# A change to a kernel

A Trainium2 kernel in raw Bass. Each change is traced through the code before it is run; then its result is given, and at the end why.

## The inputs

The reference program's inputs, by name, type and shape:

~~~text
x: float32 [6250, 128]
src: int32 [206250]
dst: int32 [206250]
edge_attr_64: float32 [206250, 64]
edge_weight: float32 [206250]
L0_gnn_Wk: float32 [128, 128]
L0_gnn_bk: float32 [128]
L0_gnn_Wm: float32 [128, 128]
L0_gnn_bm: float32 [128]
L0_gnn_Wq: float32 [128, 128]
L0_gnn_bq: float32 [128]
L0_gnn_W1: float32 [128, 128]
L0_gnn_b1: float32 [128]
L0_gnn_gamma: float32 [128]
L0_gnn_beta: float32 [128]
L0_gnn_W2: float32 [128, 128]
L0_gnn_b2: float32 [128]
L1_gnn_Wq: float32 [128, 128]
L1_gnn_bq: float32 [128]
L1_gnn_Wk: float32 [128, 128]
L1_gnn_bk: float32 [128]
L1_gnn_Wv: float32 [128, 128]
L1_gnn_bv: float32 [128]
L1_gnn_We: float32 [64, 8]
L1_gnn_be: float32 [8]
L1_gnn_Wo: float32 [128, 128]
L1_gnn_bo: float32 [128]
L2_gnn_W: float32 [4, 128, 32]
L2_gnn_a_src: float32 [4, 32, 1]
L2_gnn_a_dst: float32 [4, 32, 1]
L3_gnn_W1: float32 [128, 128]
L3_gnn_b1: float32 [128]
L3_gnn_W2: float32 [128, 128]
L3_gnn_b2: float32 [128]
~~~

## The kernel

This version passes the check below. Parts that the changes do not touch are left out, as marked.

~~~python
from contextlib import ExitStack
import concourse.bass as bass
from concourse import mybir
F32 = mybir.dt.float32
I32 = mybir.dt.int32
I16 = mybir.dt.int16
BF16 = mybir.dt.bfloat16
ALU = mybir.AluOpType
ACT = mybir.ActivationFunctionType
AX = mybir.AxisListType
P = 128
N, D, E = 6250, 128, 206250
# ... lines 13 to 18 left out
T = 1612
EP = P * T
K = 13
IT = T // K
assert EP >= E and T % (2 * K) == 0
PADN = 6271
assert N <= PADN < NPAD
NN = PADN // P + 1
# ... lines 27 to 38 left out
class Seq:
# ... lines 40 to 44 left out
    def value(self, k):
        return self.base + k if self.i is None else self.i * self.per + (self.base + k)
    def wait(self):
        self.eng.wait_ge(self.sem, self.value(self.k))
# ... lines 49 to 60 left out
def graph_layers_kernel(nc, A, out):
    with ExitStack() as ctx:
        def sb(name, shape, dt=F32):
            return ctx.enter_context(nc.sbuf_tensor(name, shape, dt))
        sems = {}
        def S(name):
            if name not in sems:
                sems[name] = ctx.enter_context(nc.semaphore(name))
            return sems[name]
# ... lines 70 to 75 left out
        def dram(name, shape, dt=F32):
            return nc.dram_tensor(name, shape, dt).ap()
        psB = ctx.enter_context(nc.psum_tensor("psB", [P, 4, 512], F32))
# ... lines 79 to 82 left out
        near_ps = psB[:, :, :].rearrange("p a b -> p (a b)")
# ... lines 84 to 86 left out
        ident = sb("ident", [P, P])
        ones = sb("ones", [P, P])
        before = sb("before", [P, P])
        after = sb("after", [P, P])
# ... lines 91 to 110 left out
        oth_i = [sb(f"oth_i{o}", [P, T + 2 * K], I32) for o in range(2)]
        restart = [sb(f"restart{o}", [P, IT, K + 1], BF16) for o in range(2)]
        ew = sb("ew", [P, T])
        endix = [sb(f"endix{o}", [P, NB], I32) for o in range(2)]
        spos = [sb(f"spos{o}", [P, NB], I32) for o in range(2)]
# ... lines 116 to 121 stand in the diff
        region = sb("region", [P, 2 * K * (WS + D)])
        rows_s = [region[:, b * K * WS:(b + 1) * K * WS].rearrange("p (t w) -> p t w", w=WS) for b in range(2)]
        rows_d = [region[:, 2 * K * WS + b * K * D:2 * K * WS + (b + 1) * K * D].rearrange("p (t w) -> p t w", w=D) for b in range(2)]
        ix_s = [sb(f"ix_s{b}", [P, K], I32) for b in range(2)]
# ... lines 126 to 133 left out
        at = [0]
        def nb(g):
            return min(BPG, NN - g * BPG)
        def nb_like(g):
            return sum(nb(i) for i in range(g % 2, g, 2))
        def w_view(n):
            a = work[:, at[0]:at[0] + n]
            at[0] += n
            assert at[0] <= WORK
# ... lines 143 to 147 left out
        psrow = [w_view(K * 144) for _ in range(2)]
# ... lines 149 to 153 left out
        def spare(a, n):
            assert a + n <= NEAR_K
# ... lines 156 to 162 left out
        pcol_i = [sb(f"pcol_i{b}", [P, KE], I32) for b in range(2)]
# ... lines 164 to 166 left out
        eid_i = region[:, 2 * C:3 * C].bitcast(I32)
        HT = T // 2
        raw_src = region[:, 0:T].bitcast(I32)
        raw_dst = region[:, 2 * C:2 * C + T].bitcast(I32)
        same = region[:, 0:T]
        cmp_n = region[:, C:2 * C]
        seg_i = region[:, 3 * C:3 * C + T].bitcast(I32)
# ... lines 174 to 178 left out
        assert 2 * K * D <= H3_AT
        h3_all = region[:, H3_AT:].rearrange("p (j d) -> p j d", d=D)
        rows_3 = [region[:, b * K * D:(b + 1) * K * D].rearrange("p (t w) -> p t w", w=D) for b in range(2)]
        nid_i = sb("nid_i", [P, NB], I32)
        part_i = sb("part_i", [P, 8], I32)
        diag2 = sb("diag2", [P, 2, P])
        end_rows = [sb(f"end_rows{o}", [P, 2 * P]) for o in range(2)]
        ends_i = sb("ends_i", [P, 2], I32)
# ... lines 187 to 190 left out
        NB2 = IT // 2
        assert NB2 >= NB
        nt_c = [sb(f"nt_c{o}", [P, NB2 + 1]) for o in range(2)]
        nt_q = [sb(f"nt_q{o}", [P, NB]) for o in range(2)]
        nt_i = [sb(f"nt_i{o}", [P, NB2 + 1], I32) for o in range(2)]
# ... lines 196 to 213 left out
        next_i = sb("next_i", [P, 1], I32)
        flag_f = sb("flag_f", [P, 2])
        flag_i = sb("flag_i", [P, 1], I32)
# ... lines 217 to 221 left out
        tab_flat = tab[:, :, :].rearrange("p j w -> p (j w)")
        tab_m = [tab_flat[:, b * GN:(b + 1) * GN].rearrange("p (j d) -> p j d", d=D) for b in range(2)]
        src_rows = [work[:, 0:HT].bitcast(I16), work[:, HT:2 * HT].bitcast(I16), region[:, 2 * C + HT:2 * C + 2 * HT].bitcast(I16),
                    region[:, 3 * C + 2 * T:3 * C + 2 * T + HT].bitcast(I16), tab_flat[:, 0:HT].bitcast(I16)]
# ... lines 226 to 231 stand in the diff
        paya_dram = dram("payload_by_dst", [EP, PW])
        q0_t = dram("q0", [NN * P, D])
        k0_t = dram("k0", [NN * P, D])
        qm0_t = dram("qm0", [NN * P, 264])
        q1_t = dram("q1", [NN * P, D])
        kv1_t = dram("kv1", [NN * P, 2 * D])
# ... lines 238 to 243 stand in the diff
        edx_t = dram("start_ed2", [EP + NPAD, 4])
        class Pass:
            def __init__(self, name, H, dh, soft, tabs, tabd, near, W):
                self.name, self.H, self.dh, self.soft = name, H, dh, soft
                self.tabs, self.tabd, self.near, self.W = tabs, tabd, near, W
                self.o = 0 if name == "pB" else 1
                self.HF = near.shape[1] if near is not None else D
                self.made = 3 if near is not None else 2
                self.F = H * (dh + 1) if soft else D
                self.ps = dram(f"state_{name}", [EP + 1, W])
            def s(self, what):
# ... lines 255 to 260 stand in the diff
                hold = self.near is not None
                return {"free0": 1 + half, "free1": 1 + half, "prep": 3, "dotted": IT * hold, "steps": self.steps * IT,
                        "near_in0": 16 * half * hold, "near_in1": 16 * half * hold, "made": self.made * IT, "held": IT * hold,
                        "laid": 1 + IT, "carried": 1 + IT, "laid0": half, "laid1": half, "arg": exps, "decay": exps, "scanned": IT,
                        "sent0": 16 + 16 * half, "sent1": 16 + 16 * half, "ends_in0": 16 * nb_like(NG + 1 & ~1), "ends_in1": 16 * nb_like(NG | 1), "ends_ready": NG,
# ... lines 266 to 268 left out
            def base(self, what):
                return sum(q.total(what) for q in passes[:passes.index(self)])
            def on(self, what, value):
                return self.s(what), value + self.base(what)
        PB = Pass("pB", H0, 0, True, k0_t, q0_t, qxb_t, 12)
        PA = Pass("pA", H0, 32, False, qm0_t, k0_t, qxa_t, D)
        P1 = Pass("p1", H1, 16, True, kv1_t, q1_t, qxa_t, 144)
# ... lines 276 to 282 stand in the diff
            q.maxima_ps = near_ps[:, 0:1024] if q.early else psC
            q.turned_ps = near_ps[:, 1024:2048] if q.early else near_ps[:, 0:1024]
        few = PB.F * (K + 1)
        PB.zt, PB.prod = spare(0, D * (K + 1)), spare(1792, K * D).rearrange("p (t f) -> p t f", f=D)
        PB.bv, PB.abig, PB.st = [spare(8448 + i * few, few) for i in range(3)]
        PB.psrow = psrow_src
        PB.steps, PB.needs = 9, [("spread_out", 16 * NN)]
        PA.steps, PA.needs = 6, [("edges_ready", 1), ("qm_out", 16 * NG), ("spread_out", 32 * NN)]
        P1.steps, P1.needs = 8, [("j1_out0", 32 * (NG + 1 >> 1)), ("j1_out1", 32 * (NG >> 1))]
        P2.steps, P2.needs = 11, [("j2_out0", 32 * (NG + 1 >> 1)), ("j2_out1", 32 * (NG >> 1))]
        P3.steps, P3.needs = 3, [("j3_out", 16 * NG)]
        PB.started = [("spread_out", 16 * NN)]
        PA.started = [("spread_out", 32 * NN)]
        SCATTER = [16 * nb_like(NG + 1 & ~1), 16 * nb_like(NG | 1)]
        P1.started = [(f"scat_out{b}", SCATTER[b]) for b in range(2)]
        P2.started = [(f"scat_out{b}", 2 * SCATTER[b]) for b in range(2)]
# ... lines 299 to 303 left out
        def constants_pool(g):
            g.memset(ident[:, :], 0.0).then_inc(S("c_fill"), 1)
# ... lines 306 to 315 left out
            g.affine_select(out=ident[:, :], in_=ident[:, :], compare_op=ALU.not_equal, fill=1.0, base=0,
# ... lines 317 to 336 left out
        def zeros_chunk_sp(sp, i):
            c = 2 * K // 2
            sp.dma_start(qxa_t[0:EP, :].rearrange("(p r) w -> p (r w)", p=P)[:, bass.ds(i * (2 * K * D), 2 * K * D)].rearrange("p (r w) -> p r w", w=2 * D),
                         zero_t[:, 0:2 * D].unsqueeze(1).to_broadcast([P, c, 2 * D])).then_inc(S("zeroed_a"), 16)
        def padding_dve(v):
            nc.vector.memset(X.bitcast(I32), PADN).then_inc(S("padded"), 1)
            nc.vector.memset(Y.bitcast(I32), PADN).then_inc(S("padded"), 1)
            nc.vector.memset(xsb[:, N // P:NB, :], 0.0).then_inc(S("padded"), 1)
            nc.vector.memset(next_i[:, :], PADN).then_inc(S("padded"), 1)
            nc.vector.memset(eps_t[:, :], EPS).then_inc(S("padded"), 1)
            nc.vector.memset(ctz[:, :], 0.0).then_inc(S("dummies"), 1)
            for o in range(2):
                nc.vector.memset(oth_i[o][:, T:T + 2 * K], 0).then_inc(S("dummies"), 1)
# ... lines 350 to 355 left out
            nc.vector.memset(seg_i[PAD_ROW:P, PAD_COL:T], PADN).then_inc(S("dummies"), 1)
            nc.vector.memset(oth_i[1][PAD_ROW:P, PAD_COL:T], PADN).then_inc(S("dummies"), 1)
# ... lines 358 to 377 left out
        def loads_sp(sp):
# ... lines 379 to 382 left out
            def row(name):
# ... lines 384 to 386 left out
            with nc.allow_non_contiguous_dma(reason="the edge after each partition's run"):
                sp.dma_start(next_i[0:full - 1, :], A["dst"][0:full * C].rearrange("(p c) -> p c", c=C)[1:full, 0:1]).then_inc(S("ends_in"), 16)
                sp.dma_start(next_i[full - 1:full, :], A["dst"][full * C:full * C + 1].rearrange("(p c) -> p c", p=1)).then_inc(S("ends_in"), 16)
            for name, dst in (("src", X), ("dst", Y)):
                d = dst.bitcast(I32)
# ... lines 392 to 396 left out
            for j, nm in enumerate("kqm"):
                load(wcat0[:, j * D:(j + 1) * D], A["L0_gnn_W" + nm])
                load(bcat0[:, j * D:(j + 1) * D], row("L0_gnn_b" + nm).to_broadcast([P, D]))
            for j, nm in enumerate("qkv"):
                load(wcat1[:, j * D:(j + 1) * D], A["L1_gnn_W" + nm])
                load(bcat1[:, j * D:(j + 1) * D], row("L1_gnn_b" + nm).to_broadcast([P, D]))
            load(w1_0[:, :], A["L0_gnn_W1"])
            load(w2_0[:, :], A["L0_gnn_W2"])
            load(b2_0[:, :], row("L0_gnn_b2").to_broadcast([P, D]))
            with nc.allow_non_contiguous_dma(reason="a column of 128 values"):
# ... lines 407 to 411 left out
            with nc.allow_non_contiguous_dma(reason="a column of 8 values, repeated"):
                load(be_col[:, :], A["L1_gnn_be"].rearrange("(a h) -> a h", a=1).to_broadcast([P // 8, 8]).unsqueeze(2))
            load(wo_1[:, :], A["L1_gnn_Wo"])
            load(bo_1[:, :], row("L1_gnn_bo").to_broadcast([P, D]))
            load(w_2[:, 0:D].rearrange("i (h o) -> i h o", h=H2), A["L2_gnn_W"].rearrange("h i o -> i h o"))
            for j, nm in enumerate(("src", "dst")):
                load(avec[:, j, :], A["L2_gnn_a_" + nm].rearrange("(a h) o b -> a (h o b)", a=1).to_broadcast([P, D]))
                load(w3raw[:, j, :], A[f"L3_gnn_W{j + 1}"])
                load(b3[:, j, :], row(f"L3_gnn_b{j + 1}").to_broadcast([P, D]))
            assert n[0] == NLOADS, n[0]
            for q in passes:
                sp.dma_start(q.ps[EP:EP + 1, :], ctz[:, 0:q.W]).then_inc(S("dummy_rows"), 16)
            edges_in(sp, (("dst", seg_i), ("src", oth_i[1])), S("edges_in"))
        NLOADS = 6 + 6 + 3 + 3 + 3 + 2 + 1 + 6
        NDUMMY = 5
        def keys_dve(v):
# ... lines 428 to 430 left out
            srcs, dsts = X.bitcast(I32), Y.bitcast(I32)
            kb, ka = keyin[0].bitcast(I32), keyin[1].bitcast(I32)
# ... lines 433 to 458 left out
        def unsorted(eng):
            eng.wait_ge(S("keys_made"), 3)
            return eng.value_load(flag_i[0:1, 0:1], min_val=0, max_val=1)
# ... lines 462 to 472 left out
        SORT_STEPS = sum(4 + 2 * (k - 1) for k in range(1, LOGC))
# ... lines 474 to 499 left out
        def sort_dve(v, o):
# ... lines 501 to 513 left out
            def flip_signed(to, a, uppers, j):
                (t0, t1), ((lo0, _), (lo1, _)) = pairs_by_sign(to, j), pairs_by_sign(a, j)
                (_, hi0), (_, hi1) = pairs_by_sign(uppers, j)
# ... lines 517 to 568 left out
            assert q.k == SORT_STEPS, (q.k, SORT_STEPS)
            assert b.cur is SORTED_AT
# ... lines 571 to 573 left out
        def sort_act(act, o, lp):
            for back in range(2):
                turn = 2 * (lp - 1) + back
                for h in range(2):
# ... lines 578 to 582 left out
                    nc.scalar.copy(to, a).then_inc(S("sort_uppers"), 1)
# ... lines 584 to 612 left out
        def norm_dve(v, nm, g, q=None):
# ... lines 614 to 642 left out
        def take_dve(v, nm, ncol, g):
            n, b = nb(g), g % 2
            v.wait_ge(*proj_on(nm, "mm", g + 1))
            if g > 1:
                v.wait_ge(S(f"{nm}_out{b}"), 32 * (g // 2))
                v.wait_ge(S(f"scat_out{b}"), SCATTERED.index(nm) * SCATTER[b] + 16 * nb_like(g))
# ... lines 649 to 667 left out
        def proj_act(act, nm, g):
# ... lines 669 to 671 left out
            nc.scalar.copy(hT[:, 1, 0:nb(g) * P], psA[:, 0:nb(g) * P]).then_inc(S("proj_ht"), 1)
# ... lines 673 to 708 left out
        def proj0_sort_act(act):
# ... lines 710 to 713 left out
            for g in range(NG):
# ... lines 715 to 717 left out
                nc.scalar.copy(hT[:, 0, :], psB[:, 3, :]).then_inc(S("ht0"), 1)
# ... lines 719 to 730 left out
                nc.scalar.copy(tab_m[g % 2][:, 0:n, :], psB[:, 2, 0:n * D].rearrange("p (j d) -> p j d", d=D)).then_inc(S("tab0"), 1)
# ... lines 732 to 783 left out
        def dst_act(act, again):
# ... lines 785 to 813 left out
            did(nc.scalar.copy(nt_i[1][:, 0:NN], nt_q[1][:, 0:NN]))
            assert steps[0] == base + DST_STEPS, steps
        def dst_pe(pe, again):
# ... lines 817 to 819 left out
            nc.tensor.matmul(psB[:, 0, 0:2 * P], ones[:, :], diag2[:, :, :].rearrange("p a b -> p (a b)"), start=True, stop=True).then_inc(S("dst_rows"), 1)
        def dst_pool(g_, again):
# ... lines 822 to 824 left out
            for j in range(NN):
                if j >= 4:
                    g_.wait_ge(S("nt_counted"), again * NN + j - 3)
                g_.indirect_dma_start(dst_rows[j % 4], None, keyrow_t[1], bass.IndirectOffsetOnAxis(ap=nt_i[1][:, j:j + 1], axis=0))\
# ... lines 829 to 836 left out
        def again_sp(sp):
            sp.wait_ge(S("nt_counted"), NN)
            sp.dma_start(raw_dst, sorted_dram[1, 0:EP].bitcast(I32).rearrange("(p t) -> p t", t=T)).then_inc(S("raw_in"), 16)
            sp.wait_ge(S("raw_in"), 16)
        def again_dve(v):
# ... lines 842 to 846 left out
            q.do(nc.vector.tensor_scalar(oth_i[1][:, 0:T], raw_dst, 0x3FFFF, 0, ALU.bitwise_and, ALU.bitwise_or))
# ... lines 848 to 858 left out
        def src_sp(sp):
            sp.wait_ge(S("sort_out"), 16)
            sp.dma_start(raw_src, sorted_dram[0, 0:EP].bitcast(I32).rearrange("(p t) -> p t", t=T)).then_inc(S("raw_in"), 16)
# ... lines 862 to 882 left out
        def src_pool(g_):
# ... lines 884 to 886 left out
            for g in range(NG + ROWS_LEAD):
                if g < NG:
                    for j in range(g * BPG, g * BPG + nb(g)):
# ... lines 890 to 894 left out
                        g_.indirect_dma_start(src_rows[j % 5], None, keyrow_t[0], bass.IndirectOffsetOnAxis(ap=nt_i[0][:, j:j + 1], axis=0))\
# ... lines 896 to 898 left out
                if g >= ROWS_LEAD:
                    k = g - ROWS_LEAD
                    g_.wait_ge(S("nodes_ready"), k + 1)
                    for j in range(k * BPG, k * BPG + nb(k)):
                        g_.indirect_dma_start(qxb_t, bass.IndirectOffsetOnAxis(ap=spos[0][:, j:j + 1], axis=0), near_qk[:, 0, j, :], None).then_inc(S("spread_out"), 16)
        def spread_dst_pool(g_):
            g_.wait_ge(S("zeroed_a"), 16 * (IT // 2))
            for j in range(NN):
                g_.indirect_dma_start(qxa_t, bass.IndirectOffsetOnAxis(ap=spos[1][:, j:j + 1], axis=0), near_qk[:, 1, j, :], None).then_inc(S("spread_out"), 16)
# ... lines 908 to 923 left out
        def src_dve(v):
# ... lines 925 to 934 left out
            for h in range(2):
                q.did(nc.vector.tensor_scalar(diag2[:, h, :], ident[:, :], ends_f[:, h:h + 1], None, ALU.mult))
# ... lines 937 to 953 left out
            def rest_of_keys():
                q.did(nc.vector.tensor_copy(head_i[0][:, :], seg_i[:, 0:1]))
                q.did(nc.vector.tensor_scalar(oth_i[0][:, 0:T], raw_src, 0x1FFF, 0, ALU.bitwise_and, ALU.bitwise_or))
# ... lines 957 to 988 left out
        def payload_in(sp, c):
# ... lines 990 to 999 left out
            for j, (a, z, k) in enumerate(parts):
# ... lines 1001 to 1004 left out
                sp.dma_start(attrs[b][a:z, 0:k, :], A["edge_attr_64"][bass.ds(r, n), :].rearrange("(p t) w -> p t w", t=k)).then_inc(done, 16)
                sp.dma_start(pcol_i[b][a:z, 0:k], A["src"][bass.ds(r, n)].rearrange("(p t) -> p t", t=k)).then_inc(done, 16)
                sp.dma_start(pcol_f[b][a:z, 0:k], A["edge_weight"][bass.ds(r, n)].rearrange("(p t) -> p t", t=k)).then_inc(done, 16)
        def payload_out(sp, c):
            sp.wait_ge(S("pay_made"), c + 1)
            for t in (pay_dram, paya_dram):
                sp.dma_start(t[bass.ds(c * (P * KE), P * KE), :].rearrange("(p t) w -> p (t w)", t=KE), pays[c % 2][:, 0:KE, :].rearrange("p t w -> p (t w)")).then_inc(S(f"pay_out{c % 2}"), 16)
        PAY_AT = KE // 2 * P
        pay_ps = sum_ps[:, PAY_AT:PAY_AT + PT * P].rearrange("p (k r) -> p k r", r=P)
        def payload_pe(pe):
            def back(c):
                pe.wait_ge(S("pay_copied"), 2 * c + 2)
                for k in range(PT):
                    ins = nc.tensor.transpose(pay_ps[:, k, :], payT[:, k, :], ident[:, :])
                ins.then_inc(S("pay_mm"), 1)
            pe.wait_ge(*PB.on("prep", 3))
            for c in range(NPAY):
# ... lines 1022 to 1024 left out
                for u in range(KE // 2):
                    ins = nc.tensor.transpose(sum_ps[:, u * P:(u + 1) * P],
                                              attrs[c % 2][:, 2 * u:2 * u + 2, :].rearrange("p a w -> p (a w)"), ident[:, :])
# ... lines 1028 to 1040 left out
        def payload_act(act, c):
            if c < NPAY:
                act.wait_ge(S("attr_tr"), c + 1)
            if c:
                act.wait_ge(S("pay_mm"), 2 * c)
                nc.scalar.copy(pays[(c - 1) % 2][:, :, 2:10].rearrange("p (k t) w -> p k t w", k=PT),
# ... lines 1047 to 1051 left out
            nc.scalar.copy(attrT[:, :, :].rearrange("p a b -> p (a b)"), sum_ps[:, 0:PAY_AT])\
# ... lines 1053 to 1055 left out
            nc.scalar.copy(pays[b][:, 0:KE, 0:1].rearrange("p t w -> p (t w)"), pcol_i[b][:, :]).then_inc(S("pay_cols"), 1)
            nc.scalar.copy(pays[b][:, 0:KE, 1:2].rearrange("p t w -> p (t w)"), pcol_f[b][:, :]).then_inc(S("pay_cols"), 1)
            act.wait_ge(S("pay_cols"), c * 2 + 2)
            act.sem_inc(S("attr_free"), 1)
        def paysort_pool(g_):
            for b in range(2):
                g_.wait_ge(S(f"pay_out{b}"), 16 * NPAY)
            with g_.Fori(0, IT // 2) as i:
                for b in range(2):
# ... lines 1065 to 1067 left out
                    g_.tensor_copy(ix_s[b][:, :], oth_i[1][:, bass.ds(i * (2 * K) + b * K, K)]).then_inc(S(f"paya_ix{b}"), 1)
                    g_.wait_ge(S(f"paya_ix{b}"), i + 1)
                    g_.sem_inc(S("pool_go"), 1)
                    for k in range(K):
                        g_.indirect_dma_start(pay[b][:, k, :], None, pay_dram, bass.IndirectOffsetOnAxis(ap=ix_s[b][:, k:k + 1], axis=0))\
                          .then_inc(S(f"paya_in{b}"), 16)
        def paysort_dve(v):
            for b in range(2):
                v.sem_inc(S(f"paya_cols{b}"), 1)
            with v.Fori(0, IT // 2) as i:
                for b in range(2):
                    v.wait_ge(S(f"paya_in{b}"), i * (16 * K) + 16 * K)
                    cols = bass.ds(i * (2 * K) + b * K, K)
                    nc.vector.tensor_copy(oth_i[1][:, cols], pay[b][:, :, 0]).then_inc(S(f"paya_cols{b}"), 1)
                    nc.vector.tensor_copy(ew[:, cols], pay[b][:, :, 1]).then_inc(S(f"paya_cols{b}"), 1)
            for b in range(2):
                v.wait_ge(S(f"paya_cols{b}"), IT + 1)
# ... lines 1085 to 1087 left out
        def paysort_sp(sp):
            for b in range(2):
                sp.sem_inc(S(f"paya_out{b}"), 16)
            with sp.Fori(0, IT // 2) as i:
                for b in range(2):
                    sp.wait_ge(S(f"paya_in{b}"), i * (16 * K) + 16 * K)
                    sp.dma_start(paya_dram.rearrange("(p t) w -> p t w", t=T)[:, bass.ds(i * (2 * K) + b * K, K), :],
                                 pay[b][:, :, :]).then_inc(S(f"paya_out{b}"), 16)
            for b in range(2):
                sp.wait_ge(S(f"paya_out{b}"), 16 * (IT // 2) + 16)
        def gathered_rows(q):
            return rows_3 if q is P3 else rows_s
        def pass_pool(g_, q):
            wd_s = q.tabs.shape[1]
            to = gathered_rows(q)
            for nm in q.needs:
# ... lines 1104 to 1118 stand in the diff
            return a[:, 0:f * (K + 1)].rearrange("p (f t) -> p f t", t=K + 1)
        def head_rows(q, at=0):
            base = near_ps[:, D * (K + 1):] if q is PB else sum_ps[:, HEADS_AT:]
            return base[:, at:at + q.H * (K + 1)].rearrange("p (h t) -> p h t", t=K + 1)
        def weights_at(q, b):
            if q is P3:
                return near_ps[:, b * 512:b * 512 + K]
            return sum_ps[:, HEADS_AT:HEADS_AT + q.H * K].rearrange("p (h t) -> p h t", t=K)
        def decay_at(q, b):
            return q.abig if q is PB or q is P3 and b else q.bv
        def terms(q):
            return f_by_t(q.bv if q is PB else sum_ps, q.F)
        def pass_dve(v, q):
# ... lines 1132 to 1137 left out
            if q in (PB, PA):
# ... lines 1139 to 1143 left out
            if q is PA:
                v.wait_ge(S("edges_ready"), 1)
            for b in range(2):
                nc.vector.tensor_copy(ix_s[b][:, :], oth_i[q.o][:, b * K:(b + 1) * K]).then_inc(q.s(f"free{b}"), 1)
# ... lines 1148 to 1151 left out
            def half(i, b, last):
                c = Seq(v, q.s("steps"), q.base("steps") + b * q.steps, i, 2 * q.steps)
                t0 = i * (2 * K) + b * K
                cols = bass.ds(t0, K)
                rs = gathered_rows(q)[b]
# ... lines 1157 to 1160 left out
                def leave():
                    if q is P1:
                        c.wait()
                        v.sem_inc(q.s(f"free{b}"), 1)
                        return
# ... lines 1166 to 1172 stand in the diff
                    nc.vector.tensor_tensor(q.prod, rs[:, :, 0:D], hv[:, :, 1:K + 1].rearrange("p f t -> p t f"), ALU.mult).then_inc(q.s("dotted"), 1)
                    v.wait_ge(*q.on("dotted", n + 1))
                    if q is not PB:
                        carried()
# ... lines 1177 to 1179 left out
                if q is PA:
                    c.wait()
                    c.did(nc.vector.tensor_tensor(heads(ww, q), s, rs[:, :, 2 * D:2 * D + H].rearrange("p t h -> p h t"), ALU.subtract))
                if q is P1:
# ... lines 1184 to 1188 left out
                if q is P2:
# ... lines 1190 to 1194 left out
                if q.soft:
                    smx = head_rows(q, q.H * (K + 1)) if q is P2 else head_rows(q)
                    if q is P2:
                        c.did(nc.vector.tensor_scalar(smx[:, :, 1:K + 1], s, 0.0, None, ALU.max))
                    rsh, mx = heads(rst, q), heads(m_ext, q)
                    if q is not P1:
                        c.did(nc.vector.tensor_copy(smx[:, :, 0:1], mx[:, :, K:K + 1]))
                    if q is P1:
                        v.wait_ge(q.own("restarts"), n + 2)
                    else:
                        c.did(nc.vector.tensor_copy(rsh[:, :, 1:K + 1], restart[q.o][:, bass.ds(n, 1), 1:K + 1].to_broadcast([P, H, K])))
# ... lines 1206 to 1212 left out
                if q.soft or q is PA:
# ... lines 1214 to 1223 left out
                if q is P3:
# ... lines 1225 to 1227 left out
                elif q is PA:
# ... lines 1229 to 1231 left out
                elif dh:
                    off = D if q is P1 else 0
# ... lines 1234 to 1242 left out
                assert c.k == q.steps, (q.name, c.k, q.steps)
            if q.near is not None:
                hold_rows(0)
            for i in range(IT // 2 - 1):
                for b in range(2):
                    half(i, b, False)
            for b in range(2):
                half(IT // 2 - 1, b, b == 1)
        def near_rows_act(act, q, i, b):
# ... lines 1252 to 1255 left out
            nc.scalar.copy(f_by_t(q.zt, q.HF)[:, :, 1:K + 1].rearrange("p f t -> p t f"), rows_d[b][:, :, :].rearrange("p t w -> p (t w)")[:, 0:K * q.HF].rearrange("p (t f) -> p t f", f=q.HF))\
              .then_inc(q.s("made"), 1)
        def near_start_act(act, q, i, b):
            n = i * 2 + b
            if isinstance(i, int) and i == 0 and b == 0:
                act.wait_ge(*q.on("head_in", 16))
                nc.scalar.copy(f_by_t(q.zt, q.HF)[:, :, 0:1], head[:, 0:q.HF].unsqueeze(2)).then_inc(q.s("made"), 1)
            else:
                act.wait_ge(*q.on("dotted", n))
                nc.scalar.copy(f_by_t(q.zt, q.HF)[:, :, 0:1], f_by_t(near_ps, q.HF)[:, :, K:K + 1]).then_inc(q.s("made"), 1)
            act.wait_ge(*q.on("made", n * 3 + 2))
            nc.scalar.activation(f_by_t(near_ps, q.HF), restart[q.o][:, bass.ds(n, 1), :].to_broadcast([P, q.HF, K + 1]), ACT.Exp).then_inc(q.s("made"), 1)
        def plain_decay_act(act, q, i, b):
            n = i * 2 + b
            return nc.scalar.activation(f_by_t(decay_at(q, b), q.F), restart[q.o][:, bass.ds(n, 1), :].to_broadcast([P, q.F, K + 1]), ACT.Exp)
        def restarts_act(act, q, n):
            nc.scalar.copy(heads(rst, q)[:, :, 1:K + 1], restart[q.o][:, bass.ds(n, 1), 1:K + 1].to_broadcast([P, q.H, K])).then_inc(q.own("restarts"), 1)
        def next_rows_act(act, q, i, b):
            nc.scalar.copy(ix_s[b][:, :], oth_i[q.o][:, bass.ds(i * (2 * K) + b * K + 2 * K, K)]).then_inc(q.own(f"next{b}"), 1)
        def weighted_act(act, q, i, b):
            nc.scalar.copy(weights_at(q, b), cnt[:, bass.ds(i * (2 * K) + b * K, K)]).then_inc(q.s("made"), 1)
            plain_decay_act(act, q, i, b).then_inc(q.s("made"), 1)
        def pass_act(act, q):
# ... lines 1279 to 1284 left out
            def two(i, last):
                for b in range(2):
# ... lines 1287 to 1290 left out
                    if q is P1 and not last:
                        next_rows_act(act, q, i, b)
                    if q.soft or q is PA:
# ... lines 1294 to 1300 left out
                    elif q is PA:
# ... lines 1302 to 1307 left out
                    if q is P1 and not final:
# ... lines 1309 to 1316 left out
                    if q is P1:
                        nc.scalar.copy(head_rows(q)[:, :, 0:1], heads(m_ext, q)[:, :, K:K + 1])
                    nc.scalar.copy(bvh.rearrange("p h j t -> p (h j) t")[:, :, 0:1], stv[:, :, K:K + 1]).then_inc(q.s("carried"), 1)
                    ins = nc.scalar.copy(pr[:, :, 0:F], stv[:, :, 1:K + 1].rearrange("p f t -> p t f"))
                    if q.soft:
                        ins = nc.scalar.copy(pr[:, :, F:F + H], heads(m_ext, q)[:, :, 1:K + 1].rearrange("p h t -> p t h"))
                    if q is PB:
                        ins = nc.scalar.copy(pr[:, :, F + H:F + H + 1].rearrange("p t w -> p (t w)"), cnt[:, bass.ds(i * (2 * K) + b * K, K)])
# ... lines 1325 to 1327 left out
            if q is P1:
                for b in range(2):
                    act.sem_inc(q.own(f"next{b}"), 1)
                nc.scalar.copy(head_rows(q)[:, :, 0:1], heads(m_ext, q)[:, :, K:K + 1]).then_inc(q.own("restarts"), 1)
# ... lines 1332 to 1338 left out
            for i in range(IT // 2 - 1):
                two(i, False)
            two(IT // 2 - 1, True)
            if q is PB:
                payload_act(act, NPAY)
        def pass_store(sp, q, i, b):
            sp.wait_ge(*q.on(f"laid{b}", i + 1))
            sp.dma_start(q.ps[0:EP, :].rearrange("(p t) w -> p (t w)", t=T)[:, bass.ds(i * (2 * K * q.W) + b * K * q.W, K * q.W)],
                         q.psrow[b][:, 0:K * q.W]).then_inc(q.s(f"sent{b}"), 16)
        def bias_load(sp, n, b):
            sp.dma_start(pay[b][:, :, :].rearrange("p t w -> p (t w)"),
                         paya_dram.rearrange("(p t) w -> p (t w)", t=T)[:, bass.ds(n * (2 * K * PW) + b * K * PW, K * PW)])\
              .then_inc(S(f"bias_in{b}"), 16)
# ... lines 1352 to 1357 stand in the diff
            if q.near is not None:
                for nm in q.started:
                    sp.wait_ge(S(nm[0]), nm[1])
            for b in range(2):
                if q.near is not None:
# ... lines 1363 to 1372 stand in the diff
                    if not last and q is P1:
                        sp.wait_ge(S(f"bias_used{b}"), i + 1)
                        bias_load(sp, i + 1, b)
                    if q is PB and not b and i + 2 < NPAY:
# ... lines 1377 to 1386 left out
            for i in range(IT // 2 - peeled):
                two(i, False)
            for i in range(IT // 2 - peeled, IT // 2):
                two(i, i == IT // 2 - 1)
        def maxima_dve(v, q, c):
            dw = q.dwide[:, 0:q.H * P].rearrange("p (h r) -> p h r", h=q.H)
            c.do(nc.vector.tensor_tensor(dw, ident[:, :].unsqueeze(1).to_broadcast([P, q.H, P]),
                                         heads(m_ext, q)[:, :, K:K + 1].to_broadcast([P, q.H, P]), ALU.mult))
            v.sem_inc(q.s("carry_dve"), 1)
        def carry_dve(v, q):
# ... lines 1397 to 1399 left out
            if not q.early:
                v.wait_ge(*q.on("laid", IT + 1))
# ... lines 1402 to 1441 left out
        def carry_pool(g_, q):
            for b in range(2):
                g_.wait_ge(*q.on(f"sent{b}", 16 * (IT // 2) + 16))
            at = bass.IndirectOffsetOnAxis(ap=patch_i[q.o][:, 0:1], axis=0)
            g_.indirect_dma_start(prow[:, 0:q.W], None, q.ps, at).then_inc(q.s("prow_in"), 16)
            g_.wait_ge(*q.on("patched", 1))
            g_.indirect_dma_start(q.ps, at, prow[:, 0:q.W], None).then_inc(q.s("prow_out"), 16)
        def carry_pe(pe, q):
# ... lines 1450 to 1458 left out
            for h in range(H):
                ins = nc.tensor.transpose(q.turned_ps[:, h * P:(h + 1) * P], q.wwide[:, h * P:(h + 1) * P], ident[:, :])
# ... lines 1461 to 1468 left out
        def carry_act(act, q):
# ... lines 1470 to 1475 left out
            nc.scalar.copy(q.dwide[:, 0:n], q.turned_ps[:, 0:n]).then_inc(q.s("carry_act"), 1)
# ... lines 1477 to 1479 left out
        def ends_pool(g_, q):
            g_.wait_ge(*q.on("prow_out", 16))
            g_.wait_ge(S("dummy_rows"), 16 * NDUMMY)
            for g in range(NG + 1):
                if g < NG:
                    for j in range(g * BPG, g * BPG + nb(g)):
                        g_.indirect_dma_start(ends(q)[:, j, :], None, q.ps, bass.IndirectOffsetOnAxis(ap=endix[q.o][:, j:j + 1], axis=0))\
# ... lines 1487 to 1548 left out
        def end0_pe(pe):
            for g in range(NG):
                pe.wait_ge(*PA.on("ends_ready", g + 1))
                if g:
                    pe.wait_ge(S("e0_at"), g)
                for j in range(nb(g)):
                    ins = nc.tensor.transpose(psA[:, j * P:(j + 1) * P], ends(PA)[:, g * BPG + j, :], ident[:, :])
# ... lines 1556 to 1574 left out
        def end0_act(act):
            for g in range(NG):
                n = nb(g) * P
                act.wait_ge(S("e0_tr"), g + 1)
                nc.scalar.copy(hT[:, 0, 0:n], psA[:, 0:n]).then_inc(S("e0_at"), 1)
# ... lines 1580 to 1603 left out
        def end1_dve(v):
            def values(g):
                c = Seq(v, S("e1_steps"), g * 3)
                values_dve(v, P1, g, c, vals, lambda: v.wait_ge(S("end_tr"), g + 1))
# ... lines 1608 to 1624 left out
        def end2_dve(v):
            for g in range(NG):
                c = Seq(v, S("j3_steps"), g * E2)
                values_dve(v, P2, g, c, hst2[:, :, :], lambda: None)
# ... lines 1629 to 1640 left out
        def end1_pe(pe):
            def turn(g):
                pe.wait_ge(S("e1_steps"), g * 3 + 3)
                for j in range(nb(g)):
                    ins = nc.tensor.transpose(psD[:, j * P:(j + 1) * P], vals[:, j, :], ident[:, :])
# ... lines 1646 to 1665 left out
        def end1_act(act):
            def turned(g):
                act.wait_ge(S("end_tr"), g + 2)
                nc.scalar.copy(hT[:, 0, 0:nb(g) * P], psD[:, 0:nb(g) * P]).then_inc(S("end_at"), 1)
# ... lines 1670 to 1676 left out
        def weights3_pe(pe):
            pe.wait_ge(S("loaded"), 16 * NLOADS)
            pe.wait_ge(S("consts"), CONSTS)
            for j in range(2):
                ins = nc.tensor.transpose(psA[:, j * P:(j + 1) * P], w3raw[:, j, :], ident[:, :])
            ins.then_inc(S("pe_made"), 1)
            pe.wait_ge(S("act_made"), 2 * NB + 3)
        def weights3_act(act):
            act.wait_ge(S("pe_made"), 2)
            nc.scalar.copy(w3t[:, :, :].rearrange("p a b -> p (a b)"), psA[:, 0:2 * P]).then_inc(S("act_made"), 1)
        outs = [hst2, vals]
        def end3_dve(v):
            q = P3
# ... lines 1690 to 1700 left out
            def finish(g):
# ... lines 1702 to 1707 left out
                c.do(nc.vector.tensor_tensor(to, psB[:, 2, 0:n * P].rearrange("p (j d) -> p j d", d=D),
# ... lines 1709 to 1716 left out
        def end3_pe(pe):
            for g in range(NG):
                pe.wait_ge(S("e3_factors"), g * 2 + 2)
                for u, t in ((0, hst), (1, tab)):
                    for j in range(nb(g)):
                        ins = nc.tensor.transpose(psB[:, u, j * P:(j + 1) * P], t[:, j, 0:D], ident[:, :])
# ... lines 1723 to 1726 left out
                for j in range(nb(g)):
                    for u in range(2):
                        ins = nc.tensor.matmul(psB[:, 2, j * P:(j + 1) * P], hT[:, u, j * P:(j + 1) * P], w3t[:, u, :], start=(u == 0), stop=(u == 1))
                ins.then_inc(S("end_mm"), 1)
        def end3_act(act):
            for g in range(NG):
                n = nb(g) * P
                act.wait_ge(S("end_tr"), g + (NG + 2))
                nc.scalar.copy(hT[:, :, 0:n], psB[:, 0:2, 0:n]).then_inc(S("end_at"), 1)
# ... lines 1736 to 1748 left out
        def _(sp):
# ... lines 1750 to 1765 left out
            pass_sp(sp, PA)
# ... lines 1767 to 1769 left out
            pass_sp(sp, P1)
            proj_sp(sp, "j2", [(h2_t, 0, D + 4), (ed2_t, D + 4, D + 8)])
            pass_sp(sp, P2)
            proj_sp(sp, "j3", [(x3_t, 0, D)])
            pass_sp(sp, P3)
            end3_sp(sp)
        @block.gpsimd
        def _(g_):
# ... lines 1778 to 1788 left out
            pass_pool(g_, PA)
            carry_pool(g_, PA)
            ends_pool(g_, PA)
            scatter_pool(g_, "j1", 0, D, qxa_t)
            pass_pool(g_, P1)
            carry_pool(g_, P1)
            ends_pool(g_, P1)
            scatter_pool(g_, "j2", D + 4, D + 8, edx_t)
            pass_pool(g_, P2)
            carry_pool(g_, P2)
            ends_pool(g_, P2)
            pass_pool(g_, P3)
            carry_pool(g_, P3)
            ends_pool(g_, P3)
        @block.vector
        def _(v):
# ... lines 1805 to 1813 left out
            bias_dve(v, b2_0)
            stats_dve(v)
            with v.If(unsorted(v) > 0):
                paysort_dve(v)
# ... lines 1818 to 1823 stand in the diff
            pass_dve(v, P1)
            carry_dve(v, P1)
            end1_dve(v)
            pass_dve(v, P2)
            carry_dve(v, P2)
# ... lines 1829 to 1831 left out
            pass_dve(v, P3)
            carry_dve(v, P3)
            end3_dve(v)
        @block.scalar
        def _(act):
# ... lines 1837 to 1842 left out
                    sort_act(act, 1, lp)
                again_act(act)
            with act.If(unsorted(act) < 1):
                no_again_act(act)
# ... lines 1847 to 1852 stand in the diff
            pass_act(act, P1)
            carry_act(act, P1)
            end1_act(act)
            pass_act(act, P2)
            carry_act(act, P2)
            end2_act(act)
            pass_act(act, P3)
            carry_act(act, P3)
            end3_act(act)
        @block.tensor
        def _(pe):
# ... lines 1864 to 1867 left out
            with pe.If(unsorted(pe) > 0):
                for lp in range(1, LOGP + 1):
                    sort_pe(pe, 1, lp)
                dst_pe(pe, 1)
# ... lines 1872 to 1877 stand in the diff
            end1_pe(pe)
            carry_pe(pe, P2)
            carry_pe(pe, P3)
            end3_pe(pe)
# ... lines 1882 to 1886 left out
def kernel(**inputs):
# ... lines 1888 to 1893 left out
    for name in _INS:
        a = _np.ascontiguousarray(inputs[name])
        arrays[f"in_{name}_dram"] = a
        args[name] = nc.dram_tensor(f"in_{name}_dram", a.shape, _mybir.dt.from_np(a.dtype), kind="ExternalInput").ap()
# ... lines 1898 to 1901 left out
~~~

## The check

Each version is built for the chip and then run in the instruction-level simulator with its race detector on. The run must end, and the outputs must be finite and agree with the reference within bounds. A version can fail by a data race, a semaphore race, a deadlock, NaN or inf, wrong values, a read of memory that it has not written, or a refusal by the build. The simulator fills memory that was never written with NaN and refuses most reads of bytes that still belong to an earlier tile.

## Change 1, to the kernel above

~~~diff
--- before.py
+++ after.py
@@ -116,6 +116,9 @@
         head_i = [sb(f"head_i{o}", [P, 1], I32) for o in range(2)]
         patch_i = [sb(f"patch_i{o}", [P, 1], I32) for o in range(2)]
         head = sb("head", [P, D])
+        numbers_f = sb("numbers_f", [P, (IT // 2 - 2) // 5])
+        numbers_i = sb("numbers_i", [(IT // 2 - 2) // 5, P], I32)
+        numbers_ps = psB[:, 3, 256:256 + P]
         bias2 = [sb(f"bias2_{o}", [P, P]) for o in range(2)]
         contT = [sb(f"contT{o}", [P, P]) for o in range(2)]
         WS = 264
@@ -226,6 +229,11 @@
         pays = [pay0, hst2[:, :, :].rearrange("p j d -> p (j d)")[:, 0:KP * PW].rearrange("p (t w) -> p t w", w=PW)]
         payT = hst[:, :, :].rearrange("p j d -> p (j d)")[:, 0:PT * P].rearrange("p (k r) -> p k r", r=P)
         psrow_src = [stat[:, :, :, :].rearrange("p j a h -> p (j a h)")[:, b * K * 12:(b + 1) * K * 12] for b in range(2)]
+        PAIRS_AHEAD = 5
+        COLS_AHEAD = (IT // 2 - 2) // PAIRS_AHEAD
+        FIRST_AHEAD = PAIRS_AHEAD + 1
+        COL_AHEAD = FIRST_AHEAD * 2 * K + 2 * K - 1
+        assert 2 + PAIRS_AHEAD * COLS_AHEAD == IT // 2
         keys_dram = dram("keys_in", [2, P, C])
         sorted_dram = dram("keys_sorted", [2, P * C])
         pay_dram = dram("payload", [EP, PW])
@@ -238,6 +246,8 @@
         h2_t = dram("h2", [NN * P, D + 4])
         ed2_t = dram("ed2", [NN * P, 4])
         x3_t = dram("x3", [NN * P, D])
+        numbers_t = dram("numbers_ahead", [COLS_AHEAD, P], I32)
+        ahead_t = dram("rows_ahead", [COLS_AHEAD, P, 264])
         keyrow_t = [dram(f"keyrow{o}", [P, T], I16) for o in range(2)]
         qxb_t = dram("start_rows_by_src", [EP + NPAD, D])
         qxa_t = dram("start_rows_by_dst", [EP + NPAD, D])
@@ -255,6 +265,11 @@
                 return S(f"pass_{what}")
             def own(self, what):
                 return S(f"{self.name}_{what}")
+            def gathers(self, b):
+                return K * (IT // 2) - (COLS_AHEAD if self.ahead and b else 0)
+            def rows(self, b, value):
+                i = passes.index(self)
+                return S(f"rows{b}_{i % 3}"), value + sum(16 * q.gathers(b) for q in passes[i % 3:i:3])
             def total(self, what):
                 half = IT // 2
                 exps = IT if self.soft or self is PA else 0
@@ -276,7 +291,10 @@
         P2 = Pass("p2", H2, 32, True, h2_t, ed2_t, edx_t, 136)
         P3 = Pass("p3", 1, D, False, x3_t, None, None, D)
         passes = [PB, PA, P1, P2, P3]
+        AHEAD = [PA, P1, P2, P3]
         for q in passes:
+            q.ahead = q in AHEAD
+            q.ahead_before = AHEAD.index(q) if q.ahead else 0
             q.bv, q.abig, q.st, q.psrow, q.zt, q.prod = bv, abig, st, psrow, zt, prod
             q.early = q in (P1, P2)
             q.dwide, q.wwide = (zt[:, 0:1024], prod_flat[:, 0:1024]) if q.early else (work[:, 0:1024], work[:, 1024:2048])
@@ -1104,15 +1122,30 @@
                 g_.wait_ge(S(nm[0]), nm[1])
             if q.near is not None:
                 g_.indirect_dma_start(head[:, 0:q.HF], None, q.tabd, bass.IndirectOffsetOnAxis(ap=head_i[q.o][:, 0:1], axis=0)).then_inc(q.s("head_in"), 16)
-            with g_.Fori(0, IT // 2) as i:
+            def pair(i, short):
                 for b in range(2):
                     g_.wait_ge(*q.on(f"free{b}", i + 1))
                     if q is P1:
                         g_.wait_ge(q.own(f"next{b}"), i + 1)
                     g_.sem_inc(S("pool_go"), 1)
-                    for k in range(K):
+                    for k in range(K - (short and b)):
                         g_.indirect_dma_start(to[b][:, k, 0:wd_s], None, q.tabs, bass.IndirectOffsetOnAxis(ap=ix_s[b][:, k:k + 1], axis=0))\
-                          .then_inc(q.own(f"rows{b}"), 16)
+                          .then_inc(q.rows(b, 0)[0], 16)
+            if q.ahead:
+                pair(0, False)
+                pair(1, False)
+                with g_.Fori(0, COLS_AHEAD) as j:
+                    for u in range(PAIRS_AHEAD):
+                        pair(j * PAIRS_AHEAD + (u + 2), u == PAIRS_AHEAD - 1)
+            else:
+                with g_.Fori(0, IT // 2) as i:
+                    pair(i, False)
+        def columns_ahead(i):
+            return max(0, (i - 1) // PAIRS_AHEAD)
+        def brought(q, i, b):
+            return q.ahead and b and i >= FIRST_AHEAD and (i - FIRST_AHEAD) % PAIRS_AHEAD == 0
+        def gathered(q, i, b):
+            return 16 * (K * (i + 1) - (columns_ahead(i) if q.ahead and b else 0))
         def heads(t, q):
             return t[:, 0:q.H, :]
         def f_by_t(a, f):
@@ -1166,7 +1199,9 @@
                     c.did(nc.vector.tensor_copy(ix_s[b][:, :], oth_i[q.o][:, bass.ds(t0 + 2 * K, K)]))
                     c.wait()
                     v.sem_inc(q.s(f"free{b}"), 1)
-                v.wait_ge(q.own(f"rows{b}"), i * (16 * K) + 16 * K)
+                v.wait_ge(*q.rows(b, gathered(q, i, b)))
+                if brought(q, i, b):
+                    v.wait_ge(S("column_in"), 16 * (q.ahead_before * COLS_AHEAD + columns_ahead(i)))
                 if q.near is not None:
                     v.wait_ge(*q.on("held", n + 1))
                 if q in (PB, PA, P1):
@@ -1352,6 +1387,32 @@
         def near_load(sp, q, i, b):
             sp.dma_start(rows_d[b][:, :, :].rearrange("p t w -> p (t w)")[:, 0:K * q.HF],
                          q.near[0:EP, :].rearrange("(p t) w -> p (t w)", t=T)[:, bass.ds(i * (2 * K * q.HF) + b * K * q.HF, K * q.HF)]).then_inc(q.s(f"near_in{b}"), 16)
+        def numbers_dve(v):
+            nc.vector.tensor_copy(numbers_f[:, :], oth_i[1][:, COL_AHEAD:T:2 * K * PAIRS_AHEAD]).then_inc(S("numbers"), 1)
+        def numbers_pe(pe):
+            pe.wait_ge(S("numbers"), 1)
+            nc.tensor.transpose(numbers_ps[0:COLS_AHEAD, :], numbers_f[:, :], ident[:, :]).then_inc(S("numbers"), 1)
+        def numbers_act(act):
+            act.wait_ge(S("numbers"), 2)
+            nc.scalar.copy(numbers_i[:, :], numbers_ps[0:COLS_AHEAD, :]).then_inc(S("numbers"), 1)
+        def numbers_sp(sp):
+            sp.wait_ge(S("numbers"), 3)
+            sp.dma_start(numbers_t, numbers_i[:, :]).then_inc(S("numbers"), 16)
+            sp.wait_ge(S("numbers"), 19)
+        def row_ahead(sp, q, j, r, number):
+            wd = q.tabs.shape[1]
+            sp.dma_start(ahead_t[j, r:r + 1, 0:wd], q.tabs[bass.ds(number, 1), :]).then_inc(S(f"row_ahead{q.ahead_before % 2}"), 16)
+        def numbers_of(sp, j, a, z):
+            return nc.values_load_multi_w_load_instructions(numbers_t[j:j + 1, a:z], engines=(mybir.EngineType.SP,), min_val=0, max_val=PADN,
+                                                            skip_runtime_bounds_check_because="a row number is the number of a node, at most PADN")[1]
+        def column_in_sp(sp, q, j):
+            wd = q.tabs.shape[1]
+            sp.wait_ge(S(f"row_ahead{q.ahead_before % 2}"), (q.ahead_before // 2 * COLS_AHEAD + j + 1) * 16 * P)
+            sp.wait_ge(*q.on("free1", FIRST_AHEAD + j * PAIRS_AHEAD + 1))
+            sp.dma_start(gathered_rows(q)[1][:, K - 1, 0:wd], ahead_t[j, :, 0:wd]).then_inc(S("column_in"), 16)
+        def part_of(i):
+            u = i % PAIRS_AHEAD
+            return P * u // PAIRS_AHEAD, P * (u + 1) // PAIRS_AHEAD
         def pass_sp(sp, q):
             for b in range(2):
                 sp.sem_inc(q.s(f"sent{b}"), 16)
@@ -1363,10 +1424,26 @@
                     near_load(sp, q, 0, b)
                 if q is P1:
                     bias_load(sp, 0, b)
+            if q is AHEAD[0]:
+                numbers_sp(sp)
+            if q.ahead:
+                for nm in q.needs:
+                    sp.wait_ge(S(nm[0]), nm[1])
             def two(i, last):
                 if q is PB:
                     zeros_chunk_sp(sp, i)
+                j = i // PAIRS_AHEAD
+                fetch = q.ahead and j < COLS_AHEAD
+                if fetch:
+                    a, z = part_of(i)
+                    numbers = numbers_of(sp, j, a, z)
                 for b in range(2):
+                    if brought(q, i, 1) and not b:
+                        column_in_sp(sp, q, columns_ahead(i) - 1)
+                    if fetch:
+                        mid = (a + z) // 2
+                        for r in (range(a, mid), range(mid, z))[b]:
+                            row_ahead(sp, q, j, r, numbers[r - a])
                     if not last and q.near is not None:
                         sp.wait_ge(*q.on("made", i * 6 + (3 * b + 1)))
                         near_load(sp, q, i + 1, b)
@@ -1818,6 +1895,7 @@
             with v.If(unsorted(v) < 1):
                 nc.vector.memset(ew[PAD_ROW:P, PAD_COL:T], 0.0).then_inc(S("ew_padded"), 1)
             v.sem_inc(S("edges_ready"), 1)
+            numbers_dve(v)
             pass_dve(v, PA)
             carry_dve(v, PA)
             end0_dve(v)
@@ -1847,6 +1925,7 @@
             src_act(act)
             pass_act(act, PB)
             carry_act(act, PB)
+            numbers_act(act)
             pass_act(act, PA)
             carry_act(act, PA)
             end0_act(act)
@@ -1872,6 +1951,7 @@
             src_pe(pe)
             payload_pe(pe)
             carry_pe(pe, PB)
+            numbers_pe(pe)
             carry_pe(pe, PA)
             end0_pe(pe)
             carry_pe(pe, P1)
~~~

### Trace

1. The diff, hunk by hunk.
 - New SBUF `numbers_f` [P,12] and `numbers_i` [12,P]; `numbers_ps` is psB bank 3, columns 256:384.
 - Constants PAIRS_AHEAD, COLS_AHEAD, FIRST_AHEAD and COL_AHEAD.
 - DRAM `numbers_t` [12,128] and `ahead_t` [12,128,264].
 - `gathers` and `rows`: the rows semaphores become `rows{b}_{i%3}`, shared by passes three apart.
 - AHEAD = PA, P1, P2, P3, with `ahead_before` 0 to 3.
 - Pool: `pair`; every fifth pair drops the last gather of b=1.
 - DVE waits on the new counts, plus `column_in`.
 - SP: `numbers_sp`, `row_ahead` (one DMA per row), `column_in_sp`.
 - DVE, ACT and PE each gain one numbers step before PA.

2. Constants. T=1612 and K=13 give IT=124 and IT//2=62. COLS_AHEAD = 60//5 = 12, and 2+5*12 = 62 satisfies the assert. COL_AHEAD = 6*26+25 = 181. The slice 181:1612:130 holds 181, 311, ..., 1611, which is 12 columns, matching `numbers_f`. Pair 6, b=1, k=12 uses column 6*26+13+12 = 181, so the indices agree.

3. Does the Pool skip the same pairs that DVE expects? `pair(j * PAIRS_AHEAD + (u + 2), u == PAIRS_AHEAD - 1)` is short at 5j+6: 6, 11, ..., 61. `K - (short and b)` is 13 for b=0 and 12 for a short b=1. `brought` holds for the same twelve values. `gathered(q,6,1)` = 16*(91-1) = 1440, and Pool has then issued 91-1 gathers. At i=61, 16*(806-12) equals the total from `gathers`. The gather counts match.

4. Shared rows semaphores: P2 reuses PB's and P3 reuses PA's. Could a PB increment still be in flight? DVE waits for PB's full count in its last half, and P2's gathers wait for P2.needs, which follow PB by several passes. P2's base for b=0 is 16*806 = 12896. This closes.

5. The numbers chain. DVE increments to 1 after the copy, PE waits 1 and makes 2, ACT waits 2 and makes 3, and SP waits 3, adds 16 and waits 19. Each value has one source. `ident` was made long before. The transpose takes fp32 [128,12] to 12 partitions of PSUM; numbers up to 6271 are exact in fp32. ACT copies PSUM to int32 in SBUF, legal for that engine.

6. Does bank 3, columns 256:384, meet another user? `near_ps` columns 1792:1920 include those of `head_rows(PB)`, whose users precede PA. PE starts after `numbers_dve`, which follows `pass_dve` of PB in the DVE stream. PA's `f_by_t(near_ps, q.HF)` ends at 128*14 = 1792, and ACT issues it after `numbers_act`, whose wait of 2 covers the transpose. Some of PB's tail lies in lines left out; the printed order leaves no conflict visible.

7. Row bounds. PADN is 6271 and NN*P = 49*128 = 6272, so number 6271 is in the table. `numbers_t` is landed before its first load by the wait for 19. `q.needs` is now waited for on SP, so the tables exist before `row_ahead` reads them. Whether 26 SP registers at once fit is not settled by the printed lines.

8. `column_in`. It writes `gathered_rows(q)[1][:, K - 1, 0:wd]` after `free1` reaches FIRST_AHEAD+5j+1 = 5j+7, the same wait Pool uses for pair 5j+6, so the earlier reads are over. DVE waits 16*(12*ahead_before + j + 1) before use. The next `column_in` needs a `free1` which DVE gives only after consuming this one, so only one is in flight. This semaphore is sound.

9. `row_ahead`, first trips of PA. At i=0..4, j=0 and the parts 0:25, 25:51, 51:76, 76:102, 102:128 issue 128 DMAs, adding 16*128 = 2048 to `row_ahead0`. At i=5, `j = i // PAIRS_AHEAD` is 1, and part 0:25 of chunk 1 issues 25 more on the same semaphore. At i=6, b=0, `column_in_sp(sp, q, 0)` runs with the wait `(q.ahead_before // 2 * COLS_AHEAD + j + 1) * 16 * P` = 2048.

10. Can something other than chunk 0's rows satisfy that 2048? By i=6, SP has issued 153 row DMAs, worth 2448. The last 400 belong to chunk 1. The Trainium skill's DMA page states that completion is not FIFO per issuing engine, and that two DMAs in flight on one semaphore let a wait pass before the earlier one has landed, hence one semaphore per in-flight slot.

11. Does another wait order chunk 0's completion before chunk 1's issue? Between i=4 and i=5, SP meets `made`, `laid{b}` and the free counts of PA. Those come from ACT, DVE and Pool work on pairs 0 to 5, none of which waits on `row_ahead`; the first reader of a row is `column_in`. No printed SP line waits for `row_ahead` between the issues. Lines 1377 to 1386 are left out of the loop, but the diff adds nothing to them, so they cannot name the new semaphore. The suspicion does not close.

12. Middle trip and last. At i=31, j=5, the wait is 6*2048 = 12288, with 25 rows of chunk 6 already issued at i=30. At i=61, j=11, the wait is 12*2048 = 24576, and `fetch` is false from i=60, so that one is a full total and sound. Eleven of PA's twelve waits are loose. The parity of the semaphore name splits passes, not chunks, so it does not separate neighbouring chunks.

13. Consequence. If chunk 1's rows count in place of a late row of chunk 0, this wait alone does not keep `column_in` from reading `ahead_t[0]` before that row is written. The root is a wait that different increments can meet.

14. Across passes: P1 rewrites `ahead_t` after P1.needs, which follow PA's completed `column_in` via DVE. P2 reuses `row_ahead0` from base 24576, after PA's full total. These close.

15. Weighing. Index arithmetic, gather counts, the numbers chain and `column_in` hold. The `row_ahead` wait at i=6 of PA is open on every schedule in the ordering sense, and is the first of its kind met. A detector that orders DMAs of one queue would miss it, leaving some chance of a pass. The forecast is a semaphore race on `row_ahead0`, with a data race on `ahead_t` as its companion.

Verdict before the run: it fails with a semaphore race (chance of passing: 24 in 100).

### Result

The version failed with a semaphore race.

~~~text
SemaphoreRace: SP (I-2491) waits for semaphore $144 row_ahead0 >= 2048, which can be met by SP (I-1367) (incremented it to 16), SP (I-1372) (incremented it to 32), SP (I-1377) (incremented it to 48), SP (I-1382) (incremented it to 64), SP (I-1387) (incremented it to 80), SP (I-1392) (incremented it to 96), SP (I-1397) (incremented it to 112), SP (I-1402) (incremented it to 128), SP (I-1407) (incremented it to 144), SP (I-1412) (incremented it to 160), SP (I-1417) (incremented it to 176), SP (I-1422) (incremented it to 192), SP (I-1431) (incremented it to 208), SP (I-1436) (incremented it to 224), SP (I-1441) (incremented it to 240), SP (I-1446) (incremented it to 256), SP (I-1451) (incremented it to 272), SP (I-1456) (incremented it to 288), SP (I-1461) (incremented it to 304), SP (I-1466) (incremented it to 320), SP (I-1471) (incremented it to 336), SP (I-1476) (incremented it to 352), 
~~~

## Trying a fix

Steps 9 to 11 hold: SP's wait for `row_ahead0` >= 2048, whose list of increments is cut off, also counts chunk 1's. The repair must part neighbouring chunks; naming the semaphore by `j % 2` does, as chunk j is awaited before chunk j+2 is issued.

~~~diff
--- before.py
+++ after.py
@@ -1402,5 +1402,5 @@
         def row_ahead(sp, q, j, r, number):
             wd = q.tabs.shape[1]
-            sp.dma_start(ahead_t[j, r:r + 1, 0:wd], q.tabs[bass.ds(number, 1), :]).then_inc(S(f"row_ahead{q.ahead_before % 2}"), 16)
+            sp.dma_start(ahead_t[j, r:r + 1, 0:wd], q.tabs[bass.ds(number, 1), :]).then_inc(S(f"row_ahead{j % 2}"), 16)
         def numbers_of(sp, j, a, z):
             return nc.values_load_multi_w_load_instructions(numbers_t[j:j + 1, a:z], engines=(mybir.EngineType.SP,), min_val=0, max_val=PADN,
@@ -1408,5 +1408,5 @@
         def column_in_sp(sp, q, j):
             wd = q.tabs.shape[1]
-            sp.wait_ge(S(f"row_ahead{q.ahead_before % 2}"), (q.ahead_before // 2 * COLS_AHEAD + j + 1) * 16 * P)
+            sp.wait_ge(S(f"row_ahead{j % 2}"), (q.ahead_before * (COLS_AHEAD // 2) + j // 2 + 1) * 16 * P)
             sp.wait_ge(*q.on("free1", FIRST_AHEAD + j * PAIRS_AHEAD + 1))
             sp.dma_start(gathered_rows(q)[1][:, K - 1, 0:wd], ahead_t[j, :, 0:wd]).then_inc(S("column_in"), 16)
~~~

Chunk j is awaited at pair 5j+6, before chunk j+2 starts at 5j+10, so each wait counts every increment issued so far on its semaphore. Each parity takes six chunks a pass; four passes end at 24*2048 = 49152, the same maximum as before, with no new semaphore. Passes also close, since chunks 10 and 11 are awaited at pairs 56 and 61. The remaining risk is a second fault in `column_in` or the shared rows counts, which the first may have hidden. Chance of passing: 84 in 100.

The patched version passed the check.

The run confirms that both parities' counts close over all four passes, and the check found no second fault; it was not run on a chip. The patch cures the fault and gives up no overlap. Its base `q.ahead_before * (COLS_AHEAD // 2)` suits an even COLS_AHEAD, here 12. The cause's "Steps 9 to 11 hold" is too wide: no printed line has SP wait for step 11's "free counts" between pairs 4 and 5.

## Why change 1 failed

The deciding rule is that of the Trainium skill's DMA page: completion is not FIFO per issuing engine, so a wait for one chunk's DMAs can be met by another chunk's that are in flight on the same semaphore. The 128 DMAs of one chunk may share one, because the wait is for all of them.

Before the change Pool gathered all K rows of a half on that half's own semaphore, and started the next pair's only after `free{b}`, so no later gather on that semaphore was in flight at the wait.

By that page, this wait alone would not keep `ahead_t` from being read before a late row lands.

The trace in hindsight. Steps 9 and 10 decided it. One detail that the printed lines do not support is in step 11: "the free counts of PA" are said to be met between pairs 4 and 5, but the only SP wait on `free1` that the printed lines show is in `column_in_sp`, first called at pair 6. The conclusion stands without it. Step 6 on PB's tail and step 11 on the rest of `two` rested on left-out lines. Step 7's doubt about 26 registers is settled for the build and simulator, since the patched version keeps `numbers_of`. The companion `ahead_t` data race forecast in step 15 is not in the printed message; the patched version shows neither.

To carry over. When many DMAs are prefetched for successive chunks, check that each later chunk's increments on the same semaphore are ordered after the wait for the current chunk's full count, or after the increments which that wait counts. Where they are not, part the chunks by semaphore; two semaphores in turn are enough when chunk j is awaited before chunk j+2 is issued.
